# Two-layer GIN aggregation with residual layer norm, written with hand-placed semaphores and software-pipelined windows, with a fallback for unsorted or crowded edges

A Trainium2 kernel in raw Bass, reviewed for correctness before it was run.

## The reference

~~~python
import numpy as np
import jax
import jax.numpy as jnp
def _softmax(x, axis=-1):
    return jax.nn.softmax(x, axis=axis)
def _gelu(x):
    return jax.nn.gelu(x, approximate=True)
def _silu(x):
    return jax.nn.silu(x)
def _sigmoid(x):
    return jax.nn.sigmoid(x)
def _layernorm(x, axis=-1, eps=1e-05):
    m = jnp.mean(x, axis=axis, keepdims=True)
    v = jnp.var(x, axis=axis, keepdims=True)
    return (x - m) / jnp.sqrt(v + eps)
def _scatter_add(tgt, idx, src, axis=0):
    return tgt.at[idx].add(src)
def _segment_sum(src, seg, n):
    return jax.ops.segment_sum(src, seg, n)
kernel_name = 'mk_gnn_resnorm_d1_gnn_r8_228e2d'
def setup_inputs(seed: int=0):
    np.random.seed(seed)
    _w = jnp.asarray
    def _rec_inputs():
        import jax
        import jax.numpy as jnp
        _gk = jax.random.key(seed)
        x = -0.0002117 + 1 * jax.random.normal(jax.random.fold_in(_gk, 1), (12500, 256), jnp.float32)
        src = jax.random.randint(jax.random.fold_in(_gk, 2), (200000,), 0, 12500, jnp.int32)
        dst = jax.random.randint(jax.random.fold_in(_gk, 3), (200000,), 0, 12500, jnp.int32)
        _o = jnp.argsort(dst, stable=True)
        src = src[_o]
        dst = dst[_o]
        return (x, src, dst)
    x, src, dst = _rec_inputs()
    def _L0_gnn_setup():
        import jax, jax.numpy as jnp
        import numpy as np
        N_NODES = 12500
        N_EDGES = 200000
        NFEAT, NHID, NCLASS = (256, 512, 256)
        def _init_params(key):
            ks = jax.random.split(key, 8)
            s = 0.02
            p = {'W1a': jax.random.normal(ks[0], (NFEAT, NHID), jnp.float32) * s, 'b1a': jnp.zeros((NHID,), jnp.float32), 'W1b': jax.random.normal(ks[1], (NHID, NHID), jnp.float32) * s, 'b1b': jnp.zeros((NHID,), jnp.float32), 'W2a': jax.random.normal(ks[2], (NHID, NHID), jnp.float32) * s, 'b2a': jnp.zeros((NHID,), jnp.float32), 'W2b': jax.random.normal(ks[3], (NHID, NCLASS), jnp.float32) * s, 'b2b': jnp.zeros((NCLASS,), jnp.float32), 'eps1': jnp.zeros((), jnp.float32), 'eps2': jnp.zeros((), jnp.float32)}
            return p
        def _gin_agg(h, src, dst, eps, n_nodes):
            agg = jax.ops.segment_sum(h[src], dst, num_segments=n_nodes)
            return (1.0 + eps) * h + agg
        key = jax.random.key(seed)
        kx, ke, kp = jax.random.split(key, 3)
        x = jax.random.normal(kx, (N_NODES, NFEAT), jnp.float32)
        edge_index = jax.random.randint(ke, (2, N_EDGES), 0, N_NODES, jnp.int64)
        inp = {'x': x, 'edge_index': edge_index}
        inp.update(_init_params(kp))
        return inp
    _L0_gnn_all = _L0_gnn_setup()
    _L0_gnn_in = {k: v for k, v in _L0_gnn_all.items() if k in ('W1a', 'b1a', 'W1b', 'b1b', 'W2a', 'b2a', 'W2b', 'b2b', 'eps1', 'eps2')}
    del _L0_gnn_all
    return {'x': x, 'src': src, 'dst': dst, 'L0_gnn_W1a': _L0_gnn_in['W1a'], 'L0_gnn_b1a': _L0_gnn_in['b1a'], 'L0_gnn_W1b': _L0_gnn_in['W1b'], 'L0_gnn_b1b': _L0_gnn_in['b1b'], 'L0_gnn_W2a': _L0_gnn_in['W2a'], 'L0_gnn_b2a': _L0_gnn_in['b2a'], 'L0_gnn_W2b': _L0_gnn_in['W2b'], 'L0_gnn_b2b': _L0_gnn_in['b2b'], 'L0_gnn_eps1': _L0_gnn_in['eps1'], 'L0_gnn_eps2': _L0_gnn_in['eps2']}
def reference(x, src, dst, L0_gnn_W1a, L0_gnn_b1a, L0_gnn_W1b, L0_gnn_b1b, L0_gnn_W2a, L0_gnn_b2a, L0_gnn_W2b, L0_gnn_b2b, L0_gnn_eps1, L0_gnn_eps2):
    import jax
    import jax.numpy as jnp
    def _L0_gnn_ref(x, edge_index, W1a, b1a, W1b, b1b, W2a, b2a, W2b, b2b, eps1, eps2):
        import jax, jax.numpy as jnp
        import numpy as np
        N_NODES = 12500
        N_EDGES = 200000
        NFEAT, NHID, NCLASS = (256, 512, 256)
        def _init_params(key):
            ks = jax.random.split(key, 8)
            s = 0.02
            p = {'W1a': jax.random.normal(ks[0], (NFEAT, NHID), jnp.float32) * s, 'b1a': jnp.zeros((NHID,), jnp.float32), 'W1b': jax.random.normal(ks[1], (NHID, NHID), jnp.float32) * s, 'b1b': jnp.zeros((NHID,), jnp.float32), 'W2a': jax.random.normal(ks[2], (NHID, NHID), jnp.float32) * s, 'b2a': jnp.zeros((NHID,), jnp.float32), 'W2b': jax.random.normal(ks[3], (NHID, NCLASS), jnp.float32) * s, 'b2b': jnp.zeros((NCLASS,), jnp.float32), 'eps1': jnp.zeros((), jnp.float32), 'eps2': jnp.zeros((), jnp.float32)}
            return p
        def _gin_agg(h, src, dst, eps, n_nodes):
            agg = jax.ops.segment_sum(h[src], dst, num_segments=n_nodes)
            return (1.0 + eps) * h + agg
        src, dst = (edge_index[0], edge_index[1])
        n = x.shape[0]
        h = _gin_agg(x, src, dst, eps1, n)
        h = jax.nn.relu(h @ W1a + b1a)
        h = jax.nn.relu(h @ W1b + b1b)
        h = _gin_agg(h, src, dst, eps2, n)
        h = jax.nn.relu(h @ W2a + b2a)
        out = h @ W2b + b2b
        return out
    edge_index = jnp.stack([src, dst])
    x = _layernorm(x + _L0_gnn_ref(x, edge_index, L0_gnn_W1a, L0_gnn_b1a, L0_gnn_W1b, L0_gnn_b1b, L0_gnn_W2a, L0_gnn_b2a, L0_gnn_W2b, L0_gnn_b2b, L0_gnn_eps1, L0_gnn_eps2), axis=-1)
    return x
_drawn_inputs = setup_inputs
def setup_inputs(seed=0):
    import zlib
    import numpy as np
    out = dict(_drawn_inputs(seed))
    spreads = {'L0_gnn_b1a': (0.0, 0.291),
     'L0_gnn_b1b': (0.0, 0.1),
     'L0_gnn_b2a': (0.0, 0.282),
     'L0_gnn_b2b': (0.0, 0.1)}
    factors = {}
    for name, (base, spread) in spreads.items():
        noise = np.random.default_rng([zlib.crc32(name.encode()), seed]).standard_normal(out[name].shape)
        drawn = base * np.exp(spread * noise) if base else spread * noise
        out[name] = jnp.asarray(drawn.astype(out[name].dtype))
    for name, factor in factors.items():
        out[name] = (out[name] * factor).astype(out[name].dtype)
    return out
~~~

## The kernel

A first version; none has passed the check yet.

The kernel sums sorted edges in windows of 125 nodes. It finds each window's first edge by a two-level search, gathers 17 tiles of source rows by indirect DMA, and multiplies them by a one-hot matrix on TensorE. Four windows form a round, and the dense products of the previous round are interleaved with the sums of the current one. The second layer adds the input as a residual and normalises each row. A flag computed on the device sends unsorted or over-full edge lists to a slower general path.

~~~python
import concourse.bass as bass
from concourse import mybir
from contextlib import ExitStack
F32 = mybir.dt.float32
I32 = mybir.dt.int32
ALU = mybir.AluOpType
ACT = mybir.ActivationFunctionType
AX_X = mybir.AxisListType.X
N_NODES, N_EDGES = 12500, 200000
F_IN, F_HID, F_OUT = 256, 512, 256
P = 128
NODES_W = 125
WINS = 4
ROUNDS = N_NODES // (NODES_W * WINS)
N_WIN = ROUNDS * WINS
NODES_R = NODES_W * WINS
TILES = 17
ROOM = TILES * P
GROUPS = [(0, 4), (4, 8), (8, 12), (12, TILES)]
NG = len(GROUPS)
RING = 2 * TILES
PAD_NODE = 1 << 23
SAMPLE = 500
N_SAMP = N_EDGES // SAMPLE
N_BND = N_WIN + 1
SORT_P = 125
SORT_F = N_EDGES // SORT_P
GEN_E = 125
GEN_TILES = N_EDGES // GEN_E
KA = [F_IN // P, F_HID // P]
MB = F_HID // P
F_TAB = [F_IN, F_HID]
F_RES = [F_HID, F_OUT]
LN_EPS = 1e-5
def build(nc, x, src, dst, w1a, b1a, w1b, b1b, w2a, b2a, w2b, b2b, eps1, eps2, out):
    ctx = ExitStack()
    with ctx:
        def sb(name, shape, dt=F32):
            return ctx.enter_context(nc.sbuf_tensor(name, shape, dt))
        def sem(name):
            return ctx.enter_context(nc.semaphore(name))
        def scratch(name, shape, dt=F32):
            return nc.dram_tensor(name, shape, dt, kind="Internal").ap()
        hidden = scratch("hidden", [N_NODES, F_HID])
        src_pad = scratch("src_pad", [N_EDGES + ROOM], I32)
        dst_pad = scratch("dst_pad", [N_EDGES + ROOM], I32)
        samples_dram = scratch("samples_dram", [N_SAMP], I32)
        base_table = [scratch("base_table1", [N_NODES, F_IN]), scratch("base_table2", [N_NODES, F_HID])]
        table = [x, hidden]
        result = [hidden, out]
        rows = sb("rows", [P, RING, F_HID])
        onehot = sb("onehot", [P, 2, TILES, NODES_W])
        src_idx = sb("src_idx", [P, WINS, TILES], I32)
        dst_idx = sb("dst_idx", [P, WINS, TILES], I32)
        node_ids = sb("node_ids", [P, NODES_W])
        own = sb("own", [NODES_W, WINS, F_HID])
        z = sb("z", [NODES_W, WINS, F_HID])
        zT = sb("zT", [P, MB, NODES_R])
        aT = sb("aT", [P, MB, NODES_R])
        staged = sb("staged", [NODES_W, WINS, F_HID])
        resid = sb("resid", [NODES_W, WINS, F_OUT])
        wa = [sb("wa1", [P, KA[0], F_HID]), sb("wa2", [P, KA[1], F_HID])]
        wb = [sb("wb1", [P, MB, F_HID]), sb("wb2", [P, MB, F_OUT])]
        ba = [sb("ba1", [P, MB]), sb("ba2", [P, MB])]
        bb = [sb("bb1", [NODES_W, F_HID]), sb("bb2", [NODES_W, F_OUT])]
        ident = sb("ident", [P, P])
        ones = sb("ones", [P, P])
        eps = sb("eps", [NODES_W, 2])
        own_scale = sb("own_scale", [NODES_W, 2])
        gen_scale = sb("gen_scale", [NODES_W, 2])
        stats = sb("stats", [NODES_W, 6])
        meanvar = sb("meanvar", [NODES_W, WINS, 2])
        var_eps, std, rstd, shift = (sb(n, [NODES_W, WINS]) for n in ("var_eps", "std", "rstd", "shift"))
        pad_src = sb("pad_src", [P, TILES], I32)
        pad_dst = sb("pad_dst", [P, TILES], I32)
        bound_i = sb("bound_i", [N_BND, 1], I32)
        bound = sb("bound", [N_BND, 1])
        sample = sb("sample", [N_BND, N_SAMP], I32)
        below = sb("below", [N_BND, SAMPLE])
        block_i = sb("block_i", [N_BND, 1], I32)
        block = sb("block", [N_BND, 1])
        count = sb("count", [N_BND, 2])
        within = sb("within", [N_BND, SAMPLE], I32)
        first = sb("first", [N_BND, 1])
        unsorted = sb("unsorted", [SORT_P, 1])
        first_row = sb("first_row", [1, N_BND])
        run_len = sb("run_len", [1, N_WIN])
        flags = sb("flags", [1, 8])
        first_i = sb("first_i", [1, N_BND], I32)
        general_i = sb("general_i", [1, 1], I32)
        ids_i = sb("ids_i", [P, NODES_W], I32)
        flat = rows[:, :, :].rearrange("p a b -> p (a b)")
        dst_here = flat[0:SORT_P, 0:SORT_F].bitcast(I32)
        dst_next = flat[0:SORT_P, SORT_F:2 * SORT_F].bitcast(I32)
        falls = flat[0:SORT_P, 2 * SORT_F:3 * SORT_F]
        gen_src = sb("gen_src", [GEN_E, 1], I32)
        gen_dst = sb("gen_dst", [GEN_E, 1], I32)
        gen_row = sb("gen_row", [GEN_E, GEN_E], I32)
        gen_dst_f = sb("gen_dst_f", [GEN_E, 1])
        gen_same = sb("gen_same", [GEN_E, GEN_E])
        gen_before = sb("gen_before", [GEN_E, GEN_E])
        earlier = sb("earlier", [GEN_E, GEN_E])
        gen_dup = sb("gen_dup", [GEN_E, 1])
        gen_to = sb("gen_to", [GEN_E, 1])
        gen_to_i = sb("gen_to_i", [GEN_E, 1], I32)
        gen_in = sb("gen_in", [GEN_E, F_HID])
        gen_sum = sb("gen_sum", [GEN_E, F_HID])
        def banks(name):
            return ctx.enter_context(nc.psum_tensor(name, [P, 2, 512], F32))
        sum_ps, t_ps, a_ps, b_ps = banks("sum_ps"), banks("t_ps"), banks("a_ps"), banks("b_ps")
        setup_dma = sem("setup_dma")
        pad_dma = sem("pad_dma")
        sample_dma = sem("sample_dma")
        sample_in = sem("sample_in")
        weights_in = sem("weights_in")
        eps_in = sem("eps_in")
        pads_set = sem("pads_set")
        tail_set = sem("tail_set")
        consts_set = sem("consts_set")
        block_ready = sem("block_ready")
        within_in = sem("within_in")
        first_ready = sem("first_ready")
        first_across = sem("first_across")
        keep_ready = sem("keep_ready")
        keep_across = sem("keep_across")
        general_ready = sem("general_ready")
        src_loaded = [sem(f"src_loaded{j}") for j in range(WINS)]
        dst_loaded = [sem(f"dst_loaded{j}") for j in range(WINS)]
        own_loaded = sem("own_loaded")
        resid_loaded = sem("resid_loaded")
        rows_landed = [sem(f"rows_landed{t}") for t in range(RING)]
        onehot_built = sem("onehot_built")
        groups_summed = sem("groups_summed")
        z_done = sem("z_done")
        t_ready = sem("t_ready")
        zt_done = sem("zt_done")
        a_ready = sem("a_ready")
        at_done = sem("at_done")
        b_ready = sem("b_ready")
        b_read = sem("b_read")
        staged_done = sem("staged_done")
        var_ready = sem("var_ready")
        std_ready = sem("std_ready")
        rstd_ready = sem("rstd_ready")
        shift_ready = sem("shift_ready")
        stored = sem("stored")
        dve_step = sem("dve_step")
        gen_in_dma = sem("gen_in_dma")
        gen_scaled = sem("gen_scaled")
        gen_base_dma = sem("gen_base_dma")
        gen_gathered = sem("gen_gathered")
        gen_matrix = sem("gen_matrix")
        gen_summed = sem("gen_summed")
        gen_new = sem("gen_new")
        gen_scattered = sem("gen_scattered")
        gen_mask = sem("gen_mask")
        gen_chain = sem("gen_chain")
        ids_moved = sem("ids_moved")
        ln_chain = sem("ln_chain")
        CREDIT = 2 * NG
        def groups_after(w):
            return w * NG + NG + CREDIT
        def load_flag(eng):
            eng.wait_ge(general_ready, 1)
            return eng.value_load(general_i[0:1, 0:1], min_val=0, max_val=1)
        block_ctx = ctx.enter_context(nc.Block())
        @block_ctx.sync
        def _(sp):
            sp.dma_start(dst_here, dst.rearrange("(p f) -> p f", p=SORT_P)).then_inc(setup_dma, 16)
            sp.wait_ge(tail_set, 1)
            sp.dma_start(dst_next[0:SORT_P - 1, :],
                         dst[1:1 + (SORT_P - 1) * SORT_F].rearrange("(p f) -> p f", f=SORT_F)).then_inc(setup_dma, 16)
            sp.dma_start(dst_next[SORT_P - 1:SORT_P, 0:SORT_F - 1],
                         dst[1 + (SORT_P - 1) * SORT_F:N_EDGES].rearrange("(p f) -> p f", p=1)).then_inc(setup_dma, 16)
            with nc.allow_non_contiguous_dma(reason="one sample of each block"):
                sp.dma_start(samples_dram.rearrange("(a b) -> a b", b=1),
                             dst.rearrange("(a b) -> a b", b=SAMPLE)[:, 0:1]).then_inc(sample_dma, 16)
            sp.wait_ge(sample_dma, 16)
            sp.dma_start(sample[:, :], samples_dram.partition_broadcast(N_BND)).then_inc(sample_in, 16)
            for pad, full in ((src_pad, src), (dst_pad, dst)):
                sp.dma_start(pad[0:N_EDGES].rearrange("(a b) -> a b", a=160),
                             full.rearrange("(a b) -> a b", a=160)).then_inc(pad_dma, 16)
            sp.wait_ge(pads_set, 2)
            for pad, tile in ((src_pad, pad_src), (dst_pad, pad_dst)):
                sp.dma_start(pad[N_EDGES:].rearrange("(p t) -> p t", t=TILES), tile[:, :]).then_inc(pad_dma, 16)
            general = load_flag(sp)
            sp.wait_ge(pad_dma, 64)
            def load_window(w, j, r):
                first_edge = sp.value_load(first_i[0:1, bass.ds(w, 1)], min_val=0, max_val=N_EDGES)
                sp.dma_start(src_idx[:, j, :], src_pad[bass.ds(first_edge, ROOM)].rearrange("(p t) -> p t", t=TILES)
                             ).then_inc(src_loaded[j], 16)
                sp.dma_start(dst_idx[:, j, :], dst_pad[bass.ds(first_edge, ROOM)].rearrange("(p t) -> p t", t=TILES)
                             ).then_inc(dst_loaded[j], 16)
            def by_window(rows_ap):
                return rows_ap.rearrange("(j p) f -> p j f", p=NODES_W)
            def round_loads(r, layer, first_round):
                for j in range(WINS):
                    if not (layer == 0 and first_round):
                        sp.wait_ge(groups_summed, groups_after((r - 1) * WINS + j))
                    load_window(r * WINS + j - layer * N_WIN, j, r)
            def own_load(r, layer):
                node = r * NODES_R - layer * N_NODES
                F = F_TAB[layer]
                with sp.If(general):
                    sp.dma_start(own[:, :, 0:F], by_window(base_table[layer][bass.ds(node, NODES_R), :])
                                 ).then_inc(own_loaded, 16)
                with sp.Else():
                    sp.dma_start(own[:, :, 0:F], by_window(table[layer][bass.ds(node, NODES_R), :])
                                 ).then_inc(own_loaded, 16)
            for layer in range(2):
                F = F_TAB[layer]
                r0 = layer * ROUNDS
                round_loads(r0, layer, True)
                if layer:
                    sp.wait_ge(stored, 16 * ROUNDS)
                    sp.wait_ge(z_done, r0 * WINS)
                with sp.If(general):
                    base0 = 16 * layer * ROUNDS
                    with sp.Fori(0, ROUNDS) as s:
                        in0 = layer * (16 * ROUNDS + 48 * GEN_TILES)
                        sp.dma_start(own[:, :, 0:F], by_window(table[layer][bass.ds(s * NODES_R, NODES_R), :])
                                     ).then_inc(gen_in_dma, 16)
                        sp.wait_ge(gen_scaled, layer * ROUNDS + s + 1)
                        sp.dma_start(by_window(base_table[layer][bass.ds(s * NODES_R, NODES_R), :]), z[:, :, 0:F]
                                     ).then_inc(gen_base_dma, 16)
                        sp.wait_ge(gen_base_dma, base0 + s * 16 + 16)
                    with sp.Fori(0, GEN_TILES) as i:
                        at = i * GEN_E
                        sp.dma_start(gen_src[:, :], src[bass.ds(at, GEN_E)].rearrange("(p o) -> p o", o=1)
                                     ).then_inc(gen_in_dma, 16)
                        sp.dma_start(gen_dst[:, :], dst[bass.ds(at, GEN_E)].rearrange("(p o) -> p o", o=1)
                                     ).then_inc(gen_in_dma, 16)
                        sp.dma_start(gen_row[:, :], dst[bass.ds(at, GEN_E)].partition_broadcast(GEN_E)
                                     ).then_inc(gen_in_dma, 16)
                        sp.wait_ge(gen_scattered, layer * 16 * GEN_TILES + i * 16 + 16)
                with sp.Else():
                    sp.nop()
                own_load(r0, layer)
                with sp.Fori(r0 + 1, r0 + ROUNDS) as r:
                    round_loads(r, layer, False)
                    sp.wait_ge(z_done, r * WINS)
                    own_load(r, layer)
                    if layer:
                        sp.wait_ge(z_done, r * WINS + 1)
                        sp.dma_start(resid[:, :, :],
                                     by_window(x[bass.ds(r * NODES_R - N_NODES - NODES_R, NODES_R), :])
                                     ).then_inc(resid_loaded, 16)
                if layer:
                    sp.wait_ge(shift_ready, ROUNDS - 1)
                    sp.dma_start(resid[:, :, :], by_window(x[N_NODES - NODES_R:N_NODES, :])
                                 ).then_inc(resid_loaded, 16)
            sp.wait_ge(groups_summed, groups_after(2 * N_WIN - WINS))
            sp.dma_start(dst_idx[:, 0, :], dst_pad[N_EDGES:].rearrange("(p t) -> p t", t=TILES)
                         ).then_inc(dst_loaded[0], 16)
            sp.wait_ge(dst_loaded[0], 16 * (2 * ROUNDS + 1))
        @block_ctx.gpsimd
        def _(pool):
            pool.memset(dst_next, PAD_NODE).then_inc(tail_set, 1)
            pool.memset(pad_src[:, :], 0).then_inc(pads_set, 1)
            pool.memset(pad_dst[:, :], PAD_NODE).then_inc(pads_set, 1)
            pool.memset(ones[:, :], 1.0).then_inc(consts_set, 1)
            pool.iota(bound_i[:, :], pattern=[[0, 1]], base=0, channel_multiplier=NODES_W).then_inc(consts_set, 1)
            pool.iota(ids_i[:, :], pattern=[[1, NODES_W]], base=0, channel_multiplier=0).then_inc(consts_set, 1)
            pool.wait_ge(consts_set, 3)
            pool.affine_select(out=ident[:, :], in_=ones[:, :], compare_op=ALU.is_equal, fill=0.0, base=0,
                               pattern=[[-1, P]], channel_multiplier=1).then_inc(consts_set, 1)
            pool.affine_select(out=earlier[:, :], in_=ones[0:GEN_E, 0:GEN_E], compare_op=ALU.is_gt, fill=0.0,
                               base=0, pattern=[[-1, GEN_E]], channel_multiplier=1).then_inc(gen_mask, 1)
            pool.wait_ge(block_ready, 1)
            pool.indirect_dma_start(out=within[:, :], out_offset=None, in_=dst.rearrange("(a b) -> a b", b=SAMPLE),
                                    in_offset=bass.IndirectOffsetOnAxis(ap=block_i[:, 0:1], axis=0)
                                    ).then_inc(within_in, 16)
            general = load_flag(pool)
            for layer in range(2):
                F = F_TAB[layer]
                if layer:
                    pool.wait_ge(stored, 16 * ROUNDS)
                with pool.If(general):
                    per_layer = 16 * ROUNDS + 48 * GEN_TILES
                    with pool.Fori(0, GEN_TILES) as i:
                        pool.wait_ge(gen_in_dma, layer * per_layer + 16 * ROUNDS + i * 48 + 48)
                        pool.nop(nofuse=True)
                        for tile, tab, idx in ((gen_in, table[layer], gen_src), (gen_sum, base_table[layer], gen_dst)):
                            pool.indirect_dma_start(out=tile[:, 0:F], out_offset=None, in_=tab,
                                                    in_offset=bass.IndirectOffsetOnAxis(ap=idx[:, 0:1], axis=0)
                                                    ).then_inc(gen_gathered, 16)
                        pool.wait_ge(gen_new, layer * GEN_TILES + i + 1)
                        pool.nop(nofuse=True)
                        pool.indirect_dma_start(out=base_table[layer],
                                                out_offset=bass.IndirectOffsetOnAxis(ap=gen_to_i[:, 0:1], axis=0),
                                                in_=gen_sum[:, 0:F], in_offset=None,
                                                bounds_check=N_NODES - 1, oob_is_err=False
                                                ).then_inc(gen_scattered, 16)
                        pool.wait_ge(gen_scattered, layer * 16 * GEN_TILES + i * 16 + 16)
                with pool.Else():
                    pool.nop()
                def gather_window(w, j, r):
                    pool.wait_ge(src_loaded[j], 16 * r + 16)
                    for g, (t0, t1) in enumerate(GROUPS):
                        pool.wait_ge(groups_summed, w * NG + g + 1)
                        pool.nop(nofuse=True)
                        for t in range(t0, t1):
                            slot = (j % 2) * TILES + t
                            pool.indirect_dma_start(out=rows[:, slot, 0:F], out_offset=None, in_=table[layer],
                                                    in_offset=bass.IndirectOffsetOnAxis(ap=src_idx[:, j, t:t + 1], axis=0)
                                                    ).then_inc(rows_landed[slot], 16)
                with pool.Fori(layer * ROUNDS, layer * ROUNDS + ROUNDS) as r:
                    for j in range(WINS):
                        gather_window(r * WINS + j, j, r)
        @block_ctx.tensor
        def _(pe):
            pe.wait_ge(consts_set, 4)
            pe.wait_ge(first_ready, 2)
            nc.tensor.matmul(a_ps[0:1, 0, 0:N_BND], first[:, :], ident[0:N_BND, 0:N_BND], start=True, stop=True)
            nc.tensor.matmul(a_ps[0:1, 1, 0:1], unsorted[:, :], ones[0:SORT_P, 0:1], start=True, stop=True
                             ).then_inc(first_across, 1)
            pe.wait_ge(keep_ready, 1)
            nc.tensor.matmul(b_ps[0:NODES_W, 0, 0:1], ones[0:1, 0:NODES_W], flags[0:1, 4:5], start=True, stop=True
                             ).then_inc(keep_across, 1)
            general = load_flag(pe)
            pe.wait_ge(weights_in, 16 * 8)
            pe.sem_inc(groups_summed, CREDIT)
            for layer in range(2):
                F, K = F_TAB[layer], KA[layer]
                r0 = layer * ROUNDS
                with pe.If(general):
                    with pe.Fori(0, GEN_TILES) as i:
                        pe.wait_ge(gen_matrix, layer * GEN_TILES + i + 1)
                        pe.wait_ge(gen_gathered, layer * 32 * GEN_TILES + i * 32 + 32)
                        nc.tensor.matmul(b_ps[0:GEN_E, 0, 0:F], gen_same[:, :], gen_in[:, 0:F], start=True, stop=True
                                         ).then_inc(gen_summed, 1)
                with pe.Else():
                    pe.nop()
                def sum_window(w, j, r, bank_waits=True):
                    pe.wait_ge(onehot_built, w + 1)
                    if bank_waits:
                        pe.wait_ge(z_done, w - 1)
                    for t0, t1 in GROUPS:
                        for t in range(t0, t1):
                            slot = (j % 2) * TILES + t
                            pe.wait_ge(rows_landed[slot], 16 * (2 * r + j // 2 + 1))
                            mm = nc.tensor.matmul(sum_ps[0:NODES_W, j % 2, 0:F], onehot[:, j % 2, t, :],
                                                  rows[:, slot, 0:F], start=(t == 0), stop=(t == TILES - 1))
                        mm.then_inc(groups_summed, 1)
                def transpose_round(q):
                    for j in range(WINS):
                        pe.wait_ge(z_done, q * WINS + j + 1)
                        if j >= 2:
                            pe.wait_ge(zt_done, q * WINS + j - 1)
                        for k in range(K):
                            mm = nc.tensor.transpose(t_ps[:, j % 2, k * NODES_W:(k + 1) * NODES_W],
                                                     z[:, j, k * P:(k + 1) * P], ident[0:NODES_W, 0:NODES_W])
                        mm.then_inc(t_ready, 1)
                def first_product(q):
                    pe.wait_ge(zt_done, q * WINS + WINS)
                    for m in range(MB):
                        if m >= 2:
                            pe.wait_ge(at_done, q * MB + m - 1)
                        for k in range(K):
                            mm = nc.tensor.matmul(a_ps[:, m % 2, 0:NODES_R], wa[layer][:, k, m * P:(m + 1) * P],
                                                  zT[:, k, :], start=(k == 0), stop=(k == K - 1))
                        mm.then_inc(a_ready, 1)
                def second_product(q, windows):
                    pe.wait_ge(at_done, q * MB + MB)
                    for j in windows:
                        if j >= 2:
                            pe.wait_ge(b_read, q * WINS + j - 1)
                        for k in range(MB):
                            mm = nc.tensor.matmul(b_ps[0:NODES_W, j % 2, 0:F_RES[layer]],
                                                  aT[:, k, j * NODES_W:(j + 1) * NODES_W], wb[layer][:, k, :],
                                                  start=(k == 0), stop=(k == MB - 1))
                        mm.then_inc(b_ready, 1)
                for j in range(WINS):
                    sum_window(r0 * WINS + j, j, r0, bank_waits=(layer == 1 or j >= 2))
                with pe.Fori(r0 + 1, r0 + ROUNDS) as r:
                    sum_window(r * WINS, 0, r)
                    transpose_round(r - 1)
                    sum_window(r * WINS + 1, 1, r)
                    first_product(r - 1)
                    sum_window(r * WINS + 2, 2, r)
                    second_product(r - 1, (0, 1))
                    sum_window(r * WINS + 3, 3, r)
                    second_product(r - 1, (2, 3))
                q = r0 + ROUNDS - 1
                transpose_round(q)
                first_product(q)
                pe.wait_ge(b_read, q * WINS)
                second_product(q, range(WINS))
        @block_ctx.scalar
        def _(act):
            with nc.allow_non_contiguous_dma(reason="biases to partitions, once"):
                for layer, (a, b) in enumerate(((w1a, w1b), (w2a, w2b))):
                    act.dma_start(wa[layer][:, :, :], a.rearrange("(k p) n -> p k n", p=P)).then_inc(weights_in, 16)
                    act.dma_start(wb[layer][:, :, :], b.rearrange("(k p) n -> p k n", p=P)).then_inc(weights_in, 16)
                for layer, (a, b) in enumerate(((b1a, b1b), (b2a, b2b))):
                    act.dma_start(ba[layer][:, :], a.rearrange("(m p) -> p m", p=P)).then_inc(weights_in, 16)
                    act.dma_start(bb[layer][:, :], b.partition_broadcast(NODES_W)).then_inc(weights_in, 16)
                for layer, e in enumerate((eps1, eps2)):
                    act.dma_start(eps[:, layer:layer + 1], e.partition_broadcast(NODES_W)).then_inc(eps_in, 16)
            act.wait_ge(weights_in, 16 * 8)
            for layer in range(2):
                K = KA[layer]
                r0 = layer * ROUNDS
                def dense_out(q):
                    for j in range(WINS):
                        act.wait_ge(t_ready, q * WINS + j + 1)
                        nc.scalar.activation(
                            zT[:, 0:K, j * NODES_W:(j + 1) * NODES_W],
                            t_ps[:, j % 2, 0:K * NODES_W].rearrange("p (k n) -> p k n", k=K),
                            ACT.Copy).then_inc(zt_done, 1)
                    for m in range(MB):
                        act.wait_ge(a_ready, q * MB + m + 1)
                        nc.scalar.activation(aT[:, m, :], a_ps[:, m % 2, 0:NODES_R], ACT.Relu,
                                             bias=ba[layer][:, m:m + 1]).then_inc(at_done, 1)
                    if layer == 0:
                        for j in range(WINS):
                            act.wait_ge(b_read, q * WINS + j + 1)
                            nc.scalar.activation(staged[:, j, :], staged[:, j, :], ACT.Relu).then_inc(staged_done, 1)
                    else:
                        act.wait_ge(var_ready, q - ROUNDS + 1)
                        nc.scalar.activation(std[:, :], var_eps[:, :], ACT.Sqrt).then_inc(std_ready, 1)
                        act.wait_ge(shift_ready, q - ROUNDS + 1)
                        for j in range(WINS):
                            nc.scalar.activation(staged[:, j, 0:F_OUT], staged[:, j, 0:F_OUT], ACT.Identity,
                                                 scale=rstd[:, j:j + 1], bias=shift[:, j:j + 1]
                                                 ).then_inc(staged_done, 1)
                    act.wait_ge(staged_done, q * WINS + WINS)
                    node = q * NODES_R - layer * N_NODES
                    act.dma_start(result[layer][bass.ds(node, NODES_R), :].rearrange("(j p) f -> p j f", p=NODES_W),
                                  staged[:, :, 0:F_RES[layer]]).then_inc(stored, 16)
                    act.wait_ge(stored, q * 16 + 16)
                with act.Fori(r0, r0 + ROUNDS - 1) as q:
                    dense_out(q)
                dense_out(r0 + ROUNDS - 1)
        @block_ctx.vector
        def _(dve):
            steps = [0]
            def link(ins):
                steps[0] += 1
                ins.then_inc(dve_step, 1)
                dve.wait_ge(dve_step, steps[0])
            dve.wait_ge(consts_set, 3)
            link(nc.vector.tensor_copy(bound[:, :], bound_i[:, :]))
            nc.vector.tensor_copy(node_ids[:, :], ids_i[:, :])
            dve.wait_ge(sample_in, 16)
            link(nc.vector.tensor_scalar(below[:, 0:N_SAMP], sample[:, :], bound[:, 0:1], None, ALU.is_lt))
            link(nc.vector.tensor_reduce(out=count[:, 0:1], in_=below[:, 0:N_SAMP], axis=AX_X, op=ALU.add))
            link(nc.vector.tensor_scalar(block[:, :], count[:, 0:1], 1.0, 0.0, ALU.subtract, ALU.max))
            nc.vector.tensor_copy(block_i[:, :], block[:, :]).then_inc(block_ready, 1)
            dve.wait_ge(setup_dma, 48)
            link(nc.vector.tensor_tensor(falls, dst_here, dst_next, ALU.is_gt))
            nc.vector.tensor_reduce(out=unsorted[:, :], in_=falls, axis=AX_X, op=ALU.add).then_inc(first_ready, 1)
            dve.wait_ge(within_in, 16)
            link(nc.vector.tensor_scalar(below[:, :], within[:, :], bound[:, 0:1], None, ALU.is_lt))
            link(nc.vector.tensor_reduce(out=count[:, 1:2], in_=below[:, :], axis=AX_X, op=ALU.add))
            nc.vector.scalar_tensor_tensor(out=first[:, :], in0=block[:, :], scalar=float(SAMPLE), in1=count[:, 1:2],
                                           op0=ALU.mult, op1=ALU.add).then_inc(first_ready, 1)
            dve.wait_ge(first_across, 1)
            link(nc.vector.tensor_copy(first_row[:, :], a_ps[0:1, 0, 0:N_BND]))
            link(nc.vector.tensor_tensor(run_len[:, :], first_row[:, 1:N_BND], first_row[:, 0:N_WIN], ALU.subtract))
            link(nc.vector.tensor_reduce(out=flags[:, 0:1], in_=run_len[:, :], axis=AX_X, op=ALU.max))
            link(nc.vector.tensor_scalar(flags[:, 1:2], flags[:, 0:1], float(ROOM), None, ALU.is_gt))
            link(nc.vector.tensor_scalar(flags[:, 2:3], a_ps[0:1, 1, 0:1], 0.0, None, ALU.is_gt))
            link(nc.vector.tensor_tensor(flags[:, 3:4], flags[:, 1:2], flags[:, 2:3], ALU.max))
            link(nc.vector.tensor_scalar(flags[:, 4:5], flags[:, 3:4], -1.0, 1.0, ALU.mult, ALU.add))
            nc.vector.tensor_scalar(flags[:, 5:6], flags[:, 3:4], float(N_EDGES), None, ALU.mult).then_inc(keep_ready, 1)
            dve.wait_ge(keep_ready, 1)
            link(nc.vector.tensor_scalar(first_row[:, :], first_row[:, :], flags[:, 4:5], flags[:, 5:6],
                                         ALU.mult, ALU.add))
            link(nc.vector.tensor_copy(first_i[:, :], first_row[:, :]))
            nc.vector.tensor_copy(general_i[:, :], flags[:, 3:4]).then_inc(general_ready, 1)
            dve.wait_ge(eps_in, 32)
            dve.wait_ge(keep_across, 1)
            nc.vector.tensor_scalar(gen_scale[:, :], eps[:, :], 1.0, None, ALU.add)
            link(nc.vector.tensor_scalar(own_scale[:, :], eps[:, :], b_ps[0:NODES_W, 0, 0:1], 1.0, ALU.mult, ALU.add))
            general = load_flag(dve)
            dve.wait_ge(weights_in, 16 * 8)
            dve.wait_ge(gen_mask, 1)
            def build_onehot(w, slot, dst_slot, r):
                dve.wait_ge(dst_loaded[dst_slot], 16 * r + 16)
                nc.vector.tensor_tensor(
                    onehot[:, slot, :, :], dst_idx[:, dst_slot, :].unsqueeze(2).broadcast_to([P, TILES, NODES_W]),
                    node_ids[:, :].unsqueeze(1).broadcast_to([P, TILES, NODES_W]), ALU.is_equal
                    ).then_inc(onehot_built, 1)
                dve.wait_ge(onehot_built, w + 1)
                nc.vector.tensor_scalar(node_ids[:, :], node_ids[:, :], float(NODES_W), None, ALU.add
                                        ).then_inc(ids_moved, 1)
                dve.wait_ge(ids_moved, 2 * w + 1)
                nc.vector.scalar_tensor_tensor(out=node_ids[:, :], in0=node_ids[:, :], scalar=float(N_NODES),
                                               in1=node_ids[:, :], op0=ALU.is_lt, op1=ALU.mult).then_inc(ids_moved, 1)
                dve.wait_ge(ids_moved, 2 * w + 2)
            build_onehot(0, 0, 0, 0)
            for layer in range(2):
                F, FR = F_TAB[layer], F_RES[layer]
                r0 = layer * ROUNDS
                with dve.If(general):
                    with dve.Fori(0, ROUNDS) as s:
                        per_layer = 16 * ROUNDS + 48 * GEN_TILES
                        dve.wait_ge(gen_in_dma, layer * per_layer + s * 16 + 16)
                        nc.vector.tensor_scalar(z[:, :, 0:F], own[:, :, 0:F], gen_scale[:, layer:layer + 1], None,
                                                ALU.mult).then_inc(gen_scaled, 1)
                    with dve.Fori(0, GEN_TILES) as i:
                        n = i + layer * GEN_TILES
                        dve.wait_ge(gen_in_dma, layer * per_layer + 16 * ROUNDS + i * 48 + 48)
                        nc.vector.tensor_copy(gen_dst_f[:, :], gen_dst[:, :]).then_inc(gen_chain, 1)
                        dve.wait_ge(gen_chain, 5 * n + 1)
                        nc.vector.tensor_scalar(gen_same[:, :], gen_row[:, :], gen_dst_f[:, 0:1], None,
                                                ALU.is_equal).then_inc(gen_matrix, 1)
                        dve.wait_ge(gen_matrix, n + 1)
                        nc.vector.tensor_tensor(gen_before[:, :], gen_same[:, :], earlier[:, :], ALU.mult
                                                ).then_inc(gen_chain, 1)
                        dve.wait_ge(gen_chain, 5 * n + 2)
                        nc.vector.tensor_reduce(out=gen_dup[:, :], in_=gen_before[:, :], axis=AX_X, op=ALU.add
                                                ).then_inc(gen_chain, 1)
                        dve.wait_ge(gen_chain, 5 * n + 3)
                        nc.vector.scalar_tensor_tensor(out=gen_to[:, :], in0=gen_dup[:, :], scalar=float(N_NODES),
                                                       in1=gen_dst_f[:, :], op0=ALU.mult, op1=ALU.add
                                                       ).then_inc(gen_chain, 1)
                        dve.wait_ge(gen_chain, 5 * n + 4)
                        nc.vector.tensor_copy(gen_to_i[:, :], gen_to[:, :]).then_inc(gen_chain, 1)
                        dve.wait_ge(gen_chain, 5 * n + 5)
                        dve.wait_ge(gen_gathered, 32 * n + 32)
                        dve.wait_ge(gen_summed, n + 1)
                        nc.vector.tensor_tensor(gen_sum[:, 0:F], gen_sum[:, 0:F], b_ps[0:GEN_E, 0, 0:F], ALU.add
                                                ).then_inc(gen_new, 1)
                with dve.Else():
                    dve.nop()
                def window_z(w, j, r, reused=True):
                    dve.wait_ge(groups_summed, groups_after(w))
                    dve.wait_ge(own_loaded, 16 * r + 16)
                    if reused:
                        dve.wait_ge(t_ready, (r - 1) * WINS + j + 1)
                    nc.vector.scalar_tensor_tensor(out=z[:, j, 0:F], in0=own[:, j, 0:F],
                                                   scalar=own_scale[:, layer:layer + 1],
                                                   in1=sum_ps[0:NODES_W, j % 2, 0:F],
                                                   op0=ALU.mult, op1=ALU.add).then_inc(z_done, 1)
                def result_window(q, j):
                    v = q * WINS + j
                    dve.wait_ge(b_ready, v + 1)
                    if layer == 0:
                        nc.vector.tensor_tensor(staged[:, j, :], b_ps[0:NODES_W, j % 2, 0:FR], bb[0][:, :], ALU.add
                                                ).then_inc(b_read, 1)
                        return
                    y = staged[:, j, 0:FR]
                    n = v - N_WIN
                    nc.vector.tensor_tensor(y, b_ps[0:NODES_W, j % 2, 0:FR], bb[1][:, :], ALU.add).then_inc(b_read, 1)
                    dve.wait_ge(b_read, v + 1)
                    dve.wait_ge(resid_loaded, (q - ROUNDS) * 16 + 16)
                    nc.vector.tensor_tensor(y, y, resid[:, j, :], ALU.add).then_inc(ln_chain, 1)
                    dve.wait_ge(ln_chain, 3 * n + 1)
                    nc.vector.bn_stats(out=stats[:, :], in_=y).then_inc(ln_chain, 1)
                    dve.wait_ge(ln_chain, 3 * n + 2)
                    nc.vector.bn_aggr(out=meanvar[:, j, :], in_=stats[:, :]).then_inc(ln_chain, 1)
                    dve.wait_ge(ln_chain, 3 * n + 3)
                def norm_factors(q):
                    if layer == 0:
                        return
                    n = q - ROUNDS
                    nc.vector.tensor_scalar(var_eps[:, :], meanvar[:, :, 1], LN_EPS, None, ALU.add
                                            ).then_inc(var_ready, 1)
                    dve.wait_ge(std_ready, n + 1)
                    nc.vector.reciprocal(rstd[:, :], std[:, :]).then_inc(rstd_ready, 1)
                    dve.wait_ge(rstd_ready, n + 1)
                    nc.vector.scalar_tensor_tensor(out=shift[:, :], in0=meanvar[:, :, 0], scalar=-1.0, in1=rstd[:, :],
                                                   op0=ALU.mult, op1=ALU.mult).then_inc(shift_ready, 1)
                def sums(r, j, reused=True):
                    w = r * WINS + j
                    if reused or j:
                        dve.wait_ge(groups_summed, groups_after(w - 1))
                    build_onehot(w + 1, (j + 1) % 2, (j + 1) % WINS, r + (j + 1) // WINS)
                    window_z(w, j, r, reused)
                for j in range(WINS):
                    sums(r0, j, reused=layer == 1)
                with dve.Fori(r0 + 1, r0 + ROUNDS) as r:
                    sums(r, 0)
                    sums(r, 1)
                    sums(r, 2)
                    result_window(r - 1, 0)
                    result_window(r - 1, 1)
                    sums(r, 3)
                    result_window(r - 1, 2)
                    result_window(r - 1, 3)
                    norm_factors(r - 1)
                for j in range(WINS):
                    result_window(r0 + ROUNDS - 1, j)
                norm_factors(r0 + ROUNDS - 1)
_INS = ['x', 'src', 'dst', 'L0_gnn_W1a', 'L0_gnn_b1a', 'L0_gnn_W1b', 'L0_gnn_b1b', 'L0_gnn_W2a', 'L0_gnn_b2a',
        'L0_gnn_W2b', 'L0_gnn_b2b', 'L0_gnn_eps1', 'L0_gnn_eps2']
def kernel(**inputs):
    import numpy as _np
    import concourse.bacc as _bacc
    from concourse import mybir as _mybir
    from concourse.bass_utils import run_bass_kernel_spmd as _run
    nc = _bacc.Bacc("TRN2", target_bir_lowering=False, num_devices=1)
    arrays, args = {}, []
    for name in _INS:
        a = _np.ascontiguousarray(inputs[name])
        if a.ndim == 0:
            a = a.reshape(1)
        arrays[f"in_{name}"] = a
        args.append(nc.dram_tensor(f"in_{name}", a.shape, _mybir.dt.from_np(a.dtype), kind="ExternalInput").ap())
    out = nc.dram_tensor("out", (N_NODES, F_OUT), _mybir.dt.float32, kind="ExternalOutput").ap()
    build(nc, *args, out)
    r = _run(nc, [arrays], core_ids=[0])
    return r.results[0]["out"]
~~~

## The check

The check is the build for the chip, then a run in the instruction-level simulator with its race detector on. The run must end, and the outputs must be finite and agree with the reference within bounds. The ways it can end:

A. it passes
B. a data race: two accesses to the same memory (SBUF, PSUM or DRAM) that nothing orders, a PSUM bank conflict among them
C. a semaphore race: a wait that different increments can meet, or an increment or clear that is not ordered with a wait and can change what the wait sees
D. deadlock or hang: instructions wait on each other for ever, whether the build finds the cycle, the simulator stops, or the run times out
E. NaN or inf turns up in an output or on the way
F. wrong values: finite, but they differ from the reference by more than the check allows
G. a read of memory that was never written or still holds another tile's data, or an access out of bounds
H. the build refuses the kernel: no space, an operand or instruction that the hardware rules do not allow, or a check of the builder such as low-precision accumulation
I. the chip stops the program with an error

## The review, before the run

**Space.** `rows` takes 69,632 bytes per partition and `onehot` 17,000. The whole SBUF allocation is about 171 KiB, under the usable 208. Four PSUM tensors of two banks fill exactly eight banks. About 88 semaphores are used.

**Setup search.** `first = block * 500 + count` is a correct lower bound, including bounds 0 and 12500. `rows` doubles as scratch for `falls`. Gathers into it follow `general_ready`, which follows `first_ready` at 2, so the scratch reads are done. A window averages 2000 edges with a deviation near 45, and ROOM is 2176, so the fast path should be taken.

**Row ring.** Pool waits `w * NG + g + 1`. With CREDIT 8 this means group g of window w-2 is summed. PE waits `16 * (2 * r + j // 2 + 1)`, which matches two uses per slot per round. Safe.

**Index tiles.** `src_idx` and `dst_idx` are reloaded only after `groups_after((r - 1) * WINS + j)`, which implies the gathers and the one-hot are finished. Safe.

**PSUM.** `sum_ps` is guarded by `z_done >= w - 1`, `t_ps` by `zt_done`, and `a_ps` by `at_done`. In the loop, `b_ps` windows 0 and 1 have no direct `b_read` wait. `sum_window(r * WINS + 2, ...)` has already waited for `z_done >= 4r + 1`, which DVE raises after the previous round's `result_window(…, 3)`. Ordered.

**`staged`, `zT`, `aT`, `resid`.** The next write to `staged` needs `b_ready`, hence `at_done`, hence ScalarE past `act.wait_ge(stored, q * 16 + 16)`. `zT` and `aT` are covered through `a_ready` and the `b_read` or `var_ready` waits. Inside the loop `resid` is reloaded after `z_done >= 4r + 1`, behind the last read. Safe.

**Layer boundary.** DVE builds one-hot 100 in `sums(24, 3)` and needs `dst_loaded[0] >= 416`. SP issues that load in `round_loads(25, ...)` before it waits on `stored`, so this crossing is free.

**End of layer 1.** This place deserves the least trust. One-hots are built one window ahead without exception. For r = 49 and j = 3, `sums` calls `build_onehot(200, 0, 0, 50)`, which waits `dst_loaded[0] >= 16 * 50 + 16 = 816`. Fifty round loads give only 800. The missing 16 comes from SP's last `dst_idx[:, 0, :]` load of padding.

Before that load SP executes `sp.wait_ge(shift_ready, ROUNDS - 1)`, which needs 24. `shift_ready` rises once per `norm_factors`. Trips r = 26 to 48 give 23. The 24th is `norm_factors(48)`, at the end of trip 49, after `sums(r, 3)` in DVE program order.

DVE therefore waits for 816 from SP while SP waits for 24 from DVE. No other instruction raises either semaphore. PE, ScalarE and Pool cannot break the cycle. The padding load needed only window 196 to be summed, so it could have been issued before the `shift_ready` wait.

**Values, if the run ended.** After window 99 `node_ids` holds 12500 + f. `(node_ids < 12500) * node_ids` makes every entry 0 instead of f. In layer 2 all 125 columns of a window would then match its first node, so every node would receive that node's neighbour sum. Subtracting 12500 was needed. This is a second real fault, hidden behind the stall.

**Uninitialised reads and NaN.** The tail of `dst_next` is memset, padded sources are index 0, and every matmul operand is fully written. The variance gets `LN_EPS` before the square root. Nothing found.

**Semaphore sharing.** Setup DMAs sharing one semaphore are waited on only at their full total (48, 64, 128, 32). Loop DMAs have one transfer in flight per semaphore. No ambiguous wait found.

**Build.** Matmul widths are at most 512, each output stays in one bank, transposes fill 500 columns, and no DVE instruction takes two PSUM tensors. The general path is built but not run. A refusal there is the main remaining alternative.

A 1%, B 5%, C 2%, D 82%, E 0.5%, F 4%, G 1%, H 4%, I 0.5%

Forecast: D

## The result

The version deadlocked.

~~~text
DeadlockException: Deadlock detected!
simulate(): machine quiescent with 19 timeline(s) still parked — deadlock:
  core 0 I-2155: parked on DeviceAcquire { device: Engine { engine: PE, component: WAIT_STAGE }, role: OTHER, parts: DeviceParts { mask: 65535, mode: 0 } }
  core 0 I-2155: parked on SemWait { wait: SyncWait { sync_type: semaphore, id: 164, ant_name: Some("zt_done"), wait_mode: sem_ge_imm, wait_value: Some(197), wait_reg: None }, receive_overhead_ns: 29 }
  core 0 I-2156: parked on DeviceAcquire { device: Engine { engine: PE, component: WAIT_STAGE }, role: OTHER, parts: DeviceParts { mask: 65535, mode: 0 } }
  core 0 I-2157: parked on DeviceAcquire { device: Engine { engine: PE, component: WAIT_STAGE }, role: OTHER, parts: DeviceParts { mask: 65535, mode: 0 } }
  core 0 I-2158: parked on DeviceAcquire { device: Engine { engine: PE, component: WAIT_STAGE }, role: OTHER, parts: DeviceParts { mask: 65535, mode: 0 } }
  core 0 I-2160: parked on DeviceAcquire { device: Engine { engine: PE, component: WAIT_STAGE }, role: OTHER, parts: DeviceParts { mask: 65535, mode: 0 } }
  core 0 I-2332: parked on SemWait { wait: SyncWait { sync_type: semaphore, id: 170, ant_name: Some("var_ready"), wait_mode: sem_ge_reg, wait_value: None, wait_reg: Some("Activation_tmp_2329") }, receive_overhead_ns: 8 }
  core 0 I-2334: parked on DeviceAcquire { device: Engine { engine: Activation, component: WAIT_STAGE }, role: OTHER, parts: DeviceParts { mask: 65535, mode: 0 } }
  core 0 I-2335: parked on DeviceAcquire { device: Engine { engine: Activation, component: WAIT_STAGE }, role: OTHER, parts: DeviceParts { mask: 65535, mode: 0 } }
  core 0 I-2336: parked on DeviceAcquire { device: Engine { engine: Activation, component: WAIT_STAGE }, role: OTHER, parts: DeviceParts { mask: 65535, mode: 0 } }
  core 0 I-2337: parked on DeviceAcquire { device: Engine { engine: Activation, component: WAIT_STAGE }, role: OTHER, parts: DeviceParts { mask: 65535, mode: 0 } }
  core 0 I-2976: parked on SemWait { wait: SyncWait { sync_type: semaphore, id: 120, ant_name: Some("dst_loaded0"), wait_mode: sem_ge_reg, wait_value: None, wait_reg: Some("DVE_tmp_2973") }, receive_overhead_ns: 7 }
  core 0 I-2978: parked on DeviceAcquire { device: Engine { engine: DVE, component: WAIT_STAGE }, role: OTHER, parts: DeviceParts { mask: 65535, mode: 0 } }
  core 0 I-3108: parked on SemWait { wait: SyncWait { sync_type: semaphore, id: 96, ant_name: Some("barrier_Pool_Activation_PE_DVE_SP_gather"), wait_mode: sem_ge_imm, wait_value: Some(4), wait_reg: None }, receive_overhead_ns: 8 }
[cut]
~~~

## The repair

A later version passed the same check. Against the failing version:

~~~diff
--- before.py
+++ after.py
@@ -53,6 +53,7 @@
         src_idx = sb("src_idx", [P, WINS, TILES], I32)
         dst_idx = sb("dst_idx", [P, WINS, TILES], I32)
         node_ids = sb("node_ids", [P, NODES_W])
+        ids_over = sb("ids_over", [P, NODES_W])
         own = sb("own", [NODES_W, WINS, F_HID])
         z = sb("z", [NODES_W, WINS, F_HID])
         zT = sb("zT", [P, MB, NODES_R])
@@ -156,6 +157,7 @@
         gen_mask = sem("gen_mask")
         gen_chain = sem("gen_chain")
         ids_moved = sem("ids_moved")
+        ids_wrapped = sem("ids_wrapped")
         ln_chain = sem("ln_chain")
         CREDIT = 2 * NG
         def groups_after(w):
@@ -197,6 +199,7 @@
                 for j in range(WINS):
                     if not (layer == 0 and first_round):
                         sp.wait_ge(groups_summed, groups_after((r - 1) * WINS + j))
+                        sp.nop(nofuse=True)
                     load_window(r * WINS + j - layer * N_WIN, j, r)
             def own_load(r, layer):
                 node = r * NODES_R - layer * N_NODES
@@ -214,6 +217,7 @@
                 if layer:
                     sp.wait_ge(stored, 16 * ROUNDS)
                     sp.wait_ge(z_done, r0 * WINS)
+                    sp.nop(nofuse=True)
                 with sp.If(general):
                     base0 = 16 * layer * ROUNDS
                     with sp.Fori(0, ROUNDS) as s:
@@ -221,9 +225,11 @@
                         sp.dma_start(own[:, :, 0:F], by_window(table[layer][bass.ds(s * NODES_R, NODES_R), :])
                                      ).then_inc(gen_in_dma, 16)
                         sp.wait_ge(gen_scaled, layer * ROUNDS + s + 1)
+                        sp.nop(nofuse=True)
                         sp.dma_start(by_window(base_table[layer][bass.ds(s * NODES_R, NODES_R), :]), z[:, :, 0:F]
                                      ).then_inc(gen_base_dma, 16)
                         sp.wait_ge(gen_base_dma, base0 + s * 16 + 16)
+                        sp.nop(nofuse=True)
                     with sp.Fori(0, GEN_TILES) as i:
                         at = i * GEN_E
                         sp.dma_start(gen_src[:, :], src[bass.ds(at, GEN_E)].rearrange("(p o) -> p o", o=1)
@@ -233,26 +239,26 @@
                         sp.dma_start(gen_row[:, :], dst[bass.ds(at, GEN_E)].partition_broadcast(GEN_E)
                                      ).then_inc(gen_in_dma, 16)
                         sp.wait_ge(gen_scattered, layer * 16 * GEN_TILES + i * 16 + 16)
+                        sp.nop(nofuse=True)
                 with sp.Else():
                     sp.nop()
                 own_load(r0, layer)
                 with sp.Fori(r0 + 1, r0 + ROUNDS) as r:
                     round_loads(r, layer, False)
                     sp.wait_ge(z_done, r * WINS)
+                    sp.nop(nofuse=True)
                     own_load(r, layer)
                     if layer:
                         sp.wait_ge(z_done, r * WINS + 1)
+                        sp.nop(nofuse=True)
                         sp.dma_start(resid[:, :, :],
                                      by_window(x[bass.ds(r * NODES_R - N_NODES - NODES_R, NODES_R), :])
                                      ).then_inc(resid_loaded, 16)
-                if layer:
-                    sp.wait_ge(shift_ready, ROUNDS - 1)
-                    sp.dma_start(resid[:, :, :], by_window(x[N_NODES - NODES_R:N_NODES, :])
-                                 ).then_inc(resid_loaded, 16)
             sp.wait_ge(groups_summed, groups_after(2 * N_WIN - WINS))
             sp.dma_start(dst_idx[:, 0, :], dst_pad[N_EDGES:].rearrange("(p t) -> p t", t=TILES)
                          ).then_inc(dst_loaded[0], 16)
-            sp.wait_ge(dst_loaded[0], 16 * (2 * ROUNDS + 1))
+            sp.wait_ge(shift_ready, ROUNDS - 1)
+            sp.dma_start(resid[:, :, :], by_window(x[N_NODES - NODES_R:N_NODES, :])).then_inc(resid_loaded, 16)
         @block_ctx.gpsimd
         def _(pool):
             pool.memset(dst_next, PAD_NODE).then_inc(tail_set, 1)
@@ -485,10 +491,14 @@
                 dve.wait_ge(onehot_built, w + 1)
                 nc.vector.tensor_scalar(node_ids[:, :], node_ids[:, :], float(NODES_W), None, ALU.add
                                         ).then_inc(ids_moved, 1)
-                dve.wait_ge(ids_moved, 2 * w + 1)
-                nc.vector.scalar_tensor_tensor(out=node_ids[:, :], in0=node_ids[:, :], scalar=float(N_NODES),
-                                               in1=node_ids[:, :], op0=ALU.is_lt, op1=ALU.mult).then_inc(ids_moved, 1)
-                dve.wait_ge(ids_moved, 2 * w + 2)
+                dve.wait_ge(ids_moved, w + 1)
+                if dst_slot == WINS - 1:
+                    nc.vector.tensor_scalar(ids_over[:, :], node_ids[:, :], float(N_NODES), -float(N_NODES),
+                                            ALU.is_ge, ALU.mult).then_inc(ids_wrapped, 1)
+                    dve.wait_ge(ids_wrapped, 2 * r + 1)
+                    nc.vector.tensor_tensor(node_ids[:, :], node_ids[:, :], ids_over[:, :], ALU.add
+                                            ).then_inc(ids_wrapped, 1)
+                    dve.wait_ge(ids_wrapped, 2 * r + 2)
             build_onehot(0, 0, 0, 0)
             for layer in range(2):
                 F, FR = F_TAB[layer], F_RES[layer]
@@ -550,6 +560,7 @@
                     dve.wait_ge(ln_chain, 3 * n + 1)
                     nc.vector.bn_stats(out=stats[:, :], in_=y).then_inc(ln_chain, 1)
                     dve.wait_ge(ln_chain, 3 * n + 2)
+                    dve.nop(nofuse=True)
                     nc.vector.bn_aggr(out=meanvar[:, j, :], in_=stats[:, :]).then_inc(ln_chain, 1)
                     dve.wait_ge(ln_chain, 3 * n + 3)
                 def norm_factors(q):
~~~

## Which parts matter

Each of these was run through the same check:

- the repair without its part at lines 200 to 217 (from `load_window(r * WINS + j - layer * N_WIN, j, r)`) of the failing version: passed the check
- the repair without its part at lines 224 to 227 (from `sp.dma_start(by_window(base_table[layer][bass.ds(s * NODES_R, NODES_R)`) of the failing version: passed the check
- the repair without its part at lines 236 to 242 (from `with sp.Else():`) of the failing version: passed the check
- only the part of the repair at lines 56 to 159 (from `own = sb("own", [NODES_W, WINS, F_HID])`) of the failing version: deadlocked, as before
- only the part of the repair at lines 200 to 217 (from `load_window(r * WINS + j - layer * N_WIN, j, r)`) of the failing version: deadlocked, as before
- only the part of the repair at lines 224 to 227 (from `sp.dma_start(by_window(base_table[layer][bass.ds(s * NODES_R, NODES_R)`) of the failing version: deadlocked, as before

## Why

The fault is a circular wait between SP and DVE at the end of the second layer. Two program orders make it.

**SP.** After its last loop, SP runs `sp.wait_ge(shift_ready, ROUNDS - 1)`, then the last `resid` load, then `sp.wait_ge(groups_summed, groups_after(2 * N_WIN - WINS))`. Only then does it issue the padding load into `dst_idx[:, 0, :]` that raises `dst_loaded[0]`.

**DVE.** In trip r = 49, DVE runs `sums(r, 0)` to `sums(r, 2)`, two result windows, then `sums(r, 3)`. After that come the other two result windows and `norm_factors(r - 1)`. `sums(r, 3)` calls `build_onehot(200, 0, 0, 50)`, which waits `dst_loaded[0]` >= 16 * 50 + 16 = 816.

**The counts.** Rounds 0 to 49 raise `dst_loaded[0]` fifty times, to 800. The missing 16 is the padding load, which stands behind SP's wait for `shift_ready` at 24. Trips 26 to 48 give 23 of those. The 24th is `norm_factors(48)`, which stands behind DVE's wait for 816. No other instruction raises either semaphore ahead of these.

**The message agrees.**
- DVE is parked on `dst_loaded0` with a register value, so it is inside its loop.
- PE is parked on `zt_done` with the constant 197. That is `transpose_round(49)` at j = 2, since 196 + 2 - 1 = 197. To get there PE passed `z_done` >= 199, so DVE had finished window 198. The next `dst_loaded0` wait in DVE's code is the one in `sums(49, 3)`.
- ScalarE is parked on `var_ready` with a register value. `dense_out(48)` needs 24, and `norm_factors` has run 23 times.
- PE and ScalarE are therefore victims. SP's own line does not appear in the part printed. The barrier line does not say which engine is parked on it.

**The repair.** It issues the padding load before `sp.wait_ge(shift_ready, ROUNDS - 1)`. After SP's loop that load then waits only for `groups_after(196)` = 796, and PE supplies it by summing window 196. DVE gets 816, reaches `norm_factors(48)` and raises `shift_ready` to 24. SP then loads the last `resid`, bringing `resid_loaded` to the 400 that the last round needs. This removes the cycle and does not merely silence the check.

The deleted `sp.wait_ge(dst_loaded[0], 16 * (2 * ROUNDS + 1))` stood after the point where SP stopped, so it took no part.

**The `node_ids` change cures a second fault.** After window 99 every entry is 12500 + f. The old `op0=ALU.is_lt, op1=ALU.mult` turns each into 0, so in layer 2 all 125 columns of a window would match that window's first node. The new `ids_over` path subtracts 12500 and leaves f. The deadlock ended the run before any output could be compared.

**What the runs decide.** Three groups of `sp.nop(nofuse=True)` were each left out of the repair (lines 200 to 217, 224 to 227 and 236 to 242), and each time the check still passed. None of them is needed singly to pass this check. The first group alone, the second group alone, and the declarations at lines 56 to 159 alone each still deadlocked.

**Not settled.** These were not run:
- the move of the padding load alone, which by the code should end the hang and leave wrong values;
- the repair without the move;
- the repair without the `node_ids` change;
- the `dve.nop` before `bn_aggr`, and the `sp.nop` before the `resid` load in the loop.

By the code the needed changes are the move and the `node_ids` change; whether these two alone pass the check was not run.

## On a chip

Yes, it would hang there too: the two waits can never be met on any hardware that keeps each engine's program order. The Trainium skill's "Debugging Trainium Hangs" names an unsatisfiable set of semaphore waits as a cause of kernel hangs, ending in `NRT_TIMEOUT` or status 1204; the cycle itself rests on the code.

## The review in hindsight

The review chose D and named a cycle that the printed part of the tool's message agrees with. The deciding step was to follow the one-window lookahead to its last trip: "For r = 49 and j = 3, `sums` calls `build_onehot(200, 0, 0, 50)`, which waits `dst_loaded[0] >= 16 * 50 + 16 = 816`." It counted the supply at 800, found the only instruction that brings the rest, and read what SP executes before it. Counting `norm_factors` calls then gave 23 against 24 and closed the cycle.

It also checked the similar crossing between the layers, where the load comes before the blocking wait, and rightly called that one free.

Its second finding, that `node_ids` becomes all zeros, is right by the arithmetic, and the repair replaces those lines. No run isolates it.

One statement is too broad: "Loop DMAs have one transfer in flight per semaphore." The general path puts three loads on `gen_in_dma` and two gathers on `gen_gathered` at once. They are waited on only at their full totals, so the conclusion about ambiguous waits holds there for a different reason.

## What to carry to other kernels

When one engine works a step ahead of the others, count its waits past the last real item and find which instruction supplies the extra increment. Then read what stands in front of that supplier in its own engine's order, and check that none of it waits for something the consumer does after its own wait. When a deadlock is found, follow the values beyond it as well, because a stall can hide a wrong result.
